# A change to a kernel

A Trainium2 kernel in raw Bass. Each change is traced through the code before it is run; then its result is given, and at the end why.

## The inputs

From the reference program:

~~~python
kernel_name = 'mk_gps_d2_gnn_r32_fb1e00'
~~~

The reference program's inputs, by name, type and shape:

~~~text
x: float32 [625, 512]
src: int32 [10000]
dst: int32 [10000]
L0_gnn_t0: float32 [1]
L0_gnn_mw1_0: float32 [512, 1024]
L0_gnn_mb1_0: float32 [1024]
L0_gnn_mlg_0: float32 [1024]
L0_gnn_mlb_0: float32 [1024]
L0_gnn_mw2_0: float32 [1024, 512]
L0_gnn_mb2_0: float32 [512]
L0_gnn_t1: float32 [1]
L0_gnn_mw1_1: float32 [512, 1024]
L0_gnn_mb1_1: float32 [1024]
L0_gnn_mlg_1: float32 [1024]
L0_gnn_mlb_1: float32 [1024]
L0_gnn_mw2_1: float32 [1024, 512]
L0_gnn_mb2_1: float32 [512]
L0_gnn_t2: float32 [1]
L0_gnn_mw1_2: float32 [512, 1024]
L0_gnn_mb1_2: float32 [1024]
L0_gnn_mlg_2: float32 [1024]
L0_gnn_mlb_2: float32 [1024]
L0_gnn_mw2_2: float32 [1024, 512]
L0_gnn_mb2_2: float32 [512]
L0_gnn_lng_1: float32 [512]
L0_gnn_lnb_1: float32 [512]
L0_gnn_lng_2: float32 [512]
L0_gnn_lnb_2: float32 [512]
L0_gnn_cw: float32 [1536, 512]
L0_gnn_cb: float32 [512]
L0_mix_qkv_w: float32 [512, 1536]
L0_mix_qkv_b: float32 [1536]
L0_mix_ln_g: float32 [512]
L0_mix_ln_b: float32 [512]
L0_mix_out_w: float32 [512, 512]
L0_mix_out_b: float32 [512]
L0_ffn_Wg: float32 [512, 8]
L0_ffn_W1: float32 [8, 512, 64]
L0_ffn_b1: float32 [8, 64]
L0_ffn_W2: float32 [8, 64, 512]
L0_ffn_b2: float32 [8, 512]
L1_gnn_W_e: float32 [8, 512, 64]
L1_gnn_W_r: float32 [8, 512, 64]
L1_gnn_a: float32 [8, 320]
L1_mix_W_qkv: float32 [1536, 512]
L1_mix_b_qkv: float32 [1536]
L1_mix_W_out: float32 [512, 512]
L1_mix_b_out: float32 [512]
L1_ffn_Wg: float32 [512, 8]
L1_ffn_bg: float32 [8]
L1_ffn_W1: float32 [8, 512, 64]
L1_ffn_b1: float32 [8, 64]
L1_ffn_W2: float32 [8, 64, 512]
L1_ffn_b2: float32 [8, 512]
L1_ffn_Ws1: float32 [512, 64]
L1_ffn_bs1: float32 [64]
L1_ffn_Ws2: float32 [64, 512]
L1_ffn_bs2: float32 [512]
~~~

## The kernel

This version passes the check below. Parts that the changes do not touch are left out, as marked.

~~~python
from contextlib import ExitStack
import concourse.bass as bass
from concourse import mybir
F32 = mybir.dt.float32
F16 = mybir.dt.float16
F32R = mybir.dt.float32r
I32 = mybir.dt.int32
U32 = mybir.dt.uint32
ALU = mybir.AluOpType
ACT = mybir.ActivationFunctionType
AX_X = mybir.AxisListType.X
RMAX = bass.bass_isa.ReduceOp.max
N, E, D = 625, 10000, 512
P = 125
NT = N // P
ET = E // P
KC = D // 128
HID = 2 * D
HC = HID // 128
H, HD = 8, 64
# ... lines 21 to 28 left out
HALF = 2 * ((N + 3) // 4)
# ... lines 30 to 39 left out
WIDE = 96
# ... lines 41 to 52 left out
        at += n
    return out, at
ROW_AT, ROW_LEN = offsets(ROWS)
COL_AT, COL_LEN = offsets(COLS)
BESIDE_EDGES = ("kT", "qT", "v1", "kn", "ctx", "oT", "y1")
BESIDE_SUMS = ("pair", "exT")
def psum_jobs():
    jobs = [(("xnT", 0, i), "act") for i in range(NT)]
# ... lines 61 to 68 stand in the diff
                           lambda i: [(("moT", i), "act")], lambda i: [(("mw", i), "dve")])
        jobs += lagged(lambda i: [(("u", l, i), "dve")], lambda i: [(("gT", l, i), "act")],
                       lambda i: [(("y", l, i), "dve")])
        jobs += [(("yT", l, i), "act") for i in range(NT)]
        jobs += lagged(lambda i: [(("cw", l, i), "dve")], lambda i: [],
                       lambda i: [(("xnT", 1, i), "act")] if l + 1 == LAYERS else [])
    jobs += [(("f0", i), "dve") for i in range(NT)]
    jobs += lagged(lambda i: [(("f0T", i), "act")], lambda i: [(("f0o", i), "dve")],
                   lambda i: [], lambda i: [(("xnT", 2, i), "act")])
    jobs += [(("hre", i), "dve") for i in range(NT)]
    jobs += [(("hrT", i), "act") for i in range(NT)]
    jobs += [((name, j), "act") for name in ("kT", "qT") for j in range(KC)]
    jobs += [(("v1", i), "dve") for i in range(NT)]
    jobs += [(("kn", j), "act") for j in range(KC)]
    jobs += [(("ctx",), "dve")]
    jobs += [(("oT", j), "act") for j in range(KC)]
    jobs += [(("y1", i), "dve") for i in range(NT)]
    for g in range(NT * H + LAG):
        if g < NT * H:
            jobs += [(("pair", g // H, g % H), "dve")]
        if g >= LAG:
            i, h = divmod(g - LAG, H)
            jobs += [(("exT", i, h), "act")]
    jobs += [(("xnT", 3, i), "act") for i in range(NT)]
# ... lines 93 to 98 stand in the diff
        for n, step in enumerate(steps):
            if 0 <= i - n < NT:
                out += step(i - n) or []
    return out
class PsumRing:
    SLOTS = 4
    def __init__(self, psum, filled, emptied):
        self.psum, self.filled_sem, self.emptied_sem = psum, filled, emptied
        self.place, self.nth, count = {}, [], {"act": 0, "dve": 0}
        self.at, self.before, last = [], [], {}
        for k, (name, who) in enumerate(psum_jobs()):
# ... lines 110 to 115 left out
            self.before.append(last.get(at))
            last[at] = k
    def slot(self, name):
        return self.psum[self.at[self.place[name]]]
    def claim(self, pe, name):
        before = self.before[self.place[name]]
        if before is not None:
            who, n = self.nth[before]
            pe.wait_ge(self.emptied_sem[who], n)
        return self.slot(name)
    def filled(self, last_matmul):
        last_matmul.then_inc(self.filled_sem, 1)
    def wait_filled(self, eng, name):
        eng.wait_ge(self.filled_sem, self.place[name] + 1)
        return self.slot(name)
    def emptied(self, last_read, name):
        last_read.then_inc(self.emptied_sem[self.nth[self.place[name]][0]], 1)
    def wait_emptied(self, eng, name):
        who, n = self.nth[self.place[name]]
        eng.wait_ge(self.emptied_sem[who], n)
class Steps:
    def __init__(self, eng, sem):
        self.eng, self.sem, self.n = eng, sem, 0
    def did(self, ins):
        ins.then_inc(self.sem, 1)
        self.n += 1
        return self.n
    def wait(self, n=None):
        self.eng.wait_ge(self.sem, self.n if n is None else n)
def build_gps(nc, a, out):
    with ExitStack() as ctx:
# ... lines 147 to 149 left out
        for at, end, name in ((0, 13824, None), (13824, 18944, "ex_low"), (18944, 29184, None),
# ... lines 151 to 157 left out
        def sig(name):
            if name not in signals:
                signals[name] = ctx.enter_context(nc.semaphore(name))
            return signals[name]
        ps = ctx.enter_context(nc.psum_tensor("ps", [128, 4096], F32))
        ring = PsumRing([ps[:, 1024 * s:1024 * (s + 1)] for s in range(4)], sig("psum_filled"),
                        {"act": sig("scalar_emptied"), "dve": sig("vector_emptied")})
        table = nc.dram_tensor("table", (N, TABLE), F32, kind="Internal").ap()
        pairs = nc.dram_tensor("pairs", (N * N, H), F32, kind="Internal").ap()
        pairs_by_src = pairs.rearrange("(i p d) h -> i p (d h)", p=P, d=N)
        x = sb("x", [P, NT, D])
        counts = sb("counts", [P, NT, 2 * HALF], F32R)
# ... lines 170 to 177 left out
        small = sb("small", [128, 64 * 16])
        xn = sb("xn", [P, NT, D])
        xnT = sb("xnT", [128, KC, N])
# ... lines 181 to 190 left out
        def sm(k, *shape, parts=P):
# ... lines 192 to 194 left out
            v = small[0:parts, 64 * k:64 * k + n]
# ... lines 196 to 215 left out
        xlT = view(23552, KC, N)
        ytmp = view(26052, D, parts=P)
        gT = view(26600, HC, N)
        rec = [view(39600, 2 * HALF), view(12800, 2 * HALF)]
        high_0, high_1, low = (
            rounded[name][0:P, :].rearrange("p (s i d) -> p s i d", s=2, i=NT)
            for name in ("high_0", "high_1", "ex_low"))
        high = [high_0, high_1, high_1]
        ex_low, exm_low = low[:, 0], low[:, 1]
        one_hot = view(20000, ONE_HOTS * N, parts=P).bitcast(F16) \
            .rearrange("p (k s n) -> p k s n", k=ONE_HOTS, s=2)
        iota16 = view(25000, 320, parts=P).bitcast(F16)[:, 0:N]
        fill = view(35540, N, parts=P)
        iotai = view(34304, N, parts=P)
# ... lines 230 to 236 left out
        raw = view(36864, NT, HALF, parts=P)
        upper = view(38500, NT, HALF, parts=P)
# ... lines 239 to 264 left out
        hrT = view(16416, KC, N)
        hrTs = view(35500, H, N)
        gs = view(18916, GATHERS, TABLE, parts=P)
        gd = view(21028, GATHERS, TABLE, parts=P)
        edge_hots = view(4220, N + 1, parts=P).bitcast(F16)[:, 0:2 * N]\
            .rearrange("p (s n) -> p s n", s=2)
        edge_iota = view(34840, 320, parts=P).bitcast(F16)[:, 0:N]
# ... lines 272 to 276 left out
        edge_iota32 = view(34200, N, parts=P)
# ... lines 278 to 282 left out
        ek = view(31384, KC, N)
        kn = view(25240, NT, D, parts=P)
        qT = view(0, KC, N)
# ... lines 286 to 288 left out
        oT = view(27840, KC, N)
        v1r = view(3100, D, parts=P)
        b1or = view(3700, D, parts=P)
        DT = N * H
        pt = [view(18916 + DT * s, DT, parts=P) for s in range(2)]
        S = view(28916, H, N, parts=P)
        exTh = view(5700, H, N, parts=P)
        otmp = view(11200, D, parts=P)
        S_low = view(11800, 2, N, parts=P)
# ... lines 298 to 302 left out
        g1T = view(16824, 2, 640)
        mv = sm(0, NT, 2)
        rstd = sm(1, NT)
        nrm2 = small[0:P, 256:336]
        rn = small[0:P, 336:416]
        tn = small[0:P, 416:496]
        pw = small[0:P, 496:536].rearrange("p (i h) -> p i h", i=NT)
        zt = small[0:P, 536:541]
# ... lines 311 to 317 stand in the diff
        idf8 = small[0:P, 664:704].rearrange("p (i h) -> p i h", i=NT)
        p12 = small[0:P, 704:724].rearrange("p (k i) -> p k i", k=4)
        io8 = small[0:P, 724:732]
        kmax = small[:, 732:736]
        ksum = small[:, 736:740]
        krec = small[:, 740:744]
        smax = small[0:P, 744:744 + 88].rearrange("p (k h) -> p k h", h=H)
        rden = small[0:P, 952:960]
        ends = small[0:P, 872:952].rearrange("p (i h s) -> p i h s", i=NT, h=H)
        e8 = small[0:P, 840:872].rearrange("p (k h) -> p k h", h=H)
# ... lines 328 to 331 left out
        def _(sp):
# ... lines 333 to 345 left out
            for i in range(NT):
                load(pairs_by_src[i].rearrange("p (h d) -> p h d", h=H),
                     fill.unsqueeze(1).to_broadcast([P, H, N]), "pairs_filled")
# ... lines 349 to 372 left out
            ring.wait_emptied(sp, ("num", LAYERS - 1, KC - 1))
# ... lines 374 to 379 left out
            for n, name in enumerate(("a_abs", "a_src", "a_dst", "a_dif")):
# ... lines 381 to 405 left out
        def _(pool):
            st = Steps(pool, sig("pool_step"))
            st.did(pool.iota(iotai, pattern=[[1, N]], base=0, channel_multiplier=0,
                             allow_small_or_imprecise_dtypes=True))
            st.did(pool.memset(ident[:, :], 0.0))
            st.wait()
            pool.affine_select(out=ident[:, :], in_=ident[:, :], compare_op=ALU.not_equal, fill=1.0,
                               base=0, pattern=[[-1, 128]],
                               channel_multiplier=1).then_inc(sig("ident_ready"), 1)
            pool.memset(fill, NO_EDGE).then_inc(sig("fill_ready"), 1)
            pool.memset(twos[:, :], 2.0).then_inc(sig("ones_ready"), 1)
# ... lines 417 to 422 stand in the diff
                for _ in range(n):
                    i = seen[0] % NT
                    seen[0] += 1
                    pool.wait_ge(sig("variance_ready"), seen[0])
                    pool.tensor_tensor(rstd[:, i:i + 1], mv[:, i, 1:2], minus_half[:, 0:1],
                                       ALU.pow).then_inc(sig("rstd_ready"), 1)
            def largest_exponent(l):
                pool.wait_ge(sig("zmax_ready"), l + 1)
                pool.partition_all_reduce(zall, zmax, 128, RMAX).then_inc(sig("zall_ready"), 1)
            def leave_exm_low(l):
                for i in range(NT):
                    pool.wait_ge(sig("exm_high"), NT * l + i + 1)
                    pool.tensor_tensor(exm_low[:, i, :], exm[:, i, :],
                                       high[l][:, 1, i, :].bitcast(F32), ALU.subtract)\
# ... lines 437 to 439 left out
            for i in range(NT):
# ... lines 441 to 443 left out
                pool.tensor_scalar(ex[:, i, :], exm[:, i, :], tcol[0:P, 0:1], None, ALU.mult)\
                    .then_inc(sig("messages_ready"), 1)
            largest_exponent(0)
            for i in range(NT):
                pool.wait_ge(sig("ex_ready"), i + 1)
                pool.tensor_tensor(exm[:, i, :], exm[:, i, :], ex[:, i, :], ALU.mult)\
                    .then_inc(sig("exm_ready"), 1)
                pool.wait_ge(sig("exm_ready"), i + 1)
                pool.tensor_tensor(ex_low[:, i, :], ex[:, i, :], high[0][:, 0, i, :].bitcast(F32),
                                   ALU.subtract).then_inc(sig("ex_low_ready"), 1)
            leave_exm_low(0)
            def norms():
                pool.wait_ge(sig("square_sums"), NT)
                pool.tensor_tensor(rn, nrm2, minus_half[:, 0:1].to_broadcast([P, 80]),
                                   ALU.pow).then_inc(sig("rnorm_ready"), 1)
            for i in range(NT):
                if i == NT - 1:
                    norms()
                pool.wait_ge(sig("k_abs"), i + 1)
                st.did(pool.tensor_tensor(k3[:, i, :], k3[:, i, :], qk[:, i, D:], ALU.mult))
# ... lines 464 to 471 stand in the diff
                    leave_exm_low(l + 1)
            rsqrt_ln(2 * NT)
            pool.iota(edge_iota32, pattern=[[1, N]], base=0, channel_multiplier=0,
                      allow_small_or_imprecise_dtypes=True).then_inc(sig("edge_iota_ready"), 1)
            pool.wait_ge(sig("table_stored"), 16 * NT)
            pool.wait_ge(sig("pairs_filled"), 16 * NT)
            def gather(k, rows, ends):
# ... lines 479 to 515 left out
            for g in range(NT * H + LAG + SUM_LAG):
                i, h = divmod(g, H)
                if i < NT:
                    pool.wait_ge(sig("larger_ready"), g + 1)
                    pool.tensor_tensor(S[:, h, :], S[:, h, :], counts[:, i, 0:N].bitcast(F32),
                                       ALU.mult).then_inc(sig("pair_weighted"), 1)
# ... lines 522 to 524 left out
        def _(pe):
            mm = pe.matmul
            def turn(name, src_of, widths, at_of=None):
                slot = ring.claim(pe, name)
                for k, n in enumerate(widths):
# ... lines 530 to 532 left out
                    last = pe.transpose(slot[0:n, at:at + rows], src, ident[0:rows, 0:rows])
                ring.filled(last)
            def product(slot, m, lhsT_of, rhs_of, ks, n, extra=None):
                for lo in range(0, n, 512):
                    hi = min(lo + 512, n)
                    for k in range(ks):
                        last = mm(slot[0:m, lo:hi], lhsT_of(k), rhs_of(k)[:, lo:hi],
                                  start=(k == 0), stop=(k == ks - 1))
                return last
# ... lines 542 to 544 left out
            for n, (lo, hi) in enumerate(CHUNKS):
                if n:
                    pe.wait_ge(sig("raw_copied"), n)
                for i in range(NT):
                    mm(ps[0:P, 512 * i:512 * i + HALF], iota16z[:, 0:P], iota16z[:, 0:HALF],
                       start=True, stop=False, skip_group_check=True)
                with pe.Fori(lo, hi) as it:
                    for k in range(ONE_HOTS):
                        pe.wait_ge(sig("one_hots_ready"), it * (2 * ONE_HOTS) + 2 * (k + 1))
                        for i in range(NT):
                            last = mm(ps[0:P, 512 * i:512 * i + HALF],
                                      one_hot[:, k, 0, P * i:P * (i + 1)],
                                      one_hot[:, k, 1, 0:HALF], start=False, stop=False,
                                      skip_group_check=True)
                        last.then_inc(sig("one_hots_used"), 1)
            pe.wait_ge(sig("raw_copied"), len(CHUNKS))
            def turn_xn(n, tiles=range(NT)):
                for i in tiles:
                    pe.wait_ge(sig("xn_ready"), NT * n + i + 1)
                    turn(("xnT", n, i), lambda k: xn[:, i, 128 * k:128 * (k + 1)], [128] * KC,
# ... lines 565 to 568 left out
            for i in range(NT):
                ring.wait_emptied(pe, ("xnT", 0, i))
                slot = ring.claim(pe, ("qk", i))
                ring.filled(product(slot, P, nodes(xnT, i), lambda k: wqkv[:, k, :], KC, 2 * D))
                slot = ring.claim(pe, ("v", i))
                ring.filled(product(slot, P, nodes(xnT, i), lambda k: wqkv[:, k, 2 * D:], KC, D))
            def head_at(h):
                return 512 * (h // 4) + WIDE * (h % 4)
            def mix0():
                pe.wait_ge(sig("kf_ready"), NT)
                pe.wait_ge(sig("va_ones"), 2)
                slot = ring.claim(pe, ("kv",))
                for h in range(H):
                    at = head_at(h)
                    for i in range(NT):
                        v0 = (HD + 1) * (H * i + h)
                        last = mm(slot[:, at:at + WIDE], kf[:, i, 128 * h:128 * (h + 1)],
                                  va[:, v0:v0 + WIDE], start=(i == 0), stop=(i == NT - 1),
                                  skip_group_check=True)
                ring.filled(last)
# ... lines 589 to 592 left out
                def attend(i):
                    slot = ring.claim(pe, ("mo", i))
                    ring.wait_emptied(pe, ("kv",))
                    ring.wait_emptied(pe, ("qfT", i))
                    for h in range(H):
                        at = head_at(h)
                        last = mm(slot[0:P, at:at + WIDE], qfT[:, i % 2, P * h:P * (h + 1)],
                                  kv[:, (HD + 1) * h:(HD + 1) * h + WIDE], start=True, stop=True,
                                  skip_group_check=True)
                    ring.filled(last)
# ... lines 603 to 606 left out
                def project(i):
                    slot = ring.claim(pe, ("mw", i))
                    ring.wait_emptied(pe, ("moT", i))
                    ring.filled(product(slot, P, lambda k: moT[:, i % 2, P * k:P * (k + 1)],
                                        lambda k: wo[:, k, :], KC, D))
                lagged(turn_q, attend, turn_out, project)
            for l in range(LAYERS):
                if l == 0:
# ... lines 615 to 632 stand in the diff
                pe.wait_ge(sig("hT_ready"), KC * (l + 1))
                hT = xlT if l else xnT
                def widen(i):
                    slot = ring.claim(pe, ("u", l, i))
                    ring.filled(product(slot, P, nodes(hT, i), lambda k: w1[:, k, :], KC, HID))
                def turn_hidden(i):
                    pe.wait_ge(sig("u_normed"), NT * l + i + 1)
                    turn(("gT", l, i), lambda k: u[:, i % 2, 128 * k:128 * (k + 1)], [128] * HC,
                         four_to_bank)
                def narrow(i):
                    slot = ring.claim(pe, ("y", l, i))
# ... lines 644 to 646 left out
                    ring.filled(product(slot, P, nodes(gT, i), lambda k: w2[:, k, :], HC, D))
# ... lines 648 to 656 left out
                def mix_layers(i):
                    slot = ring.claim(pe, ("cw", l, i))
                    ring.wait_emptied(pe, ("yT", l, i))
                    ring.filled(product(slot, P, nodes(xlT, i), lambda k: cw[:, k, :], KC, D))
# ... lines 661 to 663 left out
            for i in range(NT):
                slot = ring.claim(pe, ("f0", i))
                ring.wait_emptied(pe, ("xnT", 1, i))
                ring.filled(product(slot, P, nodes(xnT, i), lambda k: f0w1[:, k, :], KC, WP))
# ... lines 668 to 671 left out
            def out_f0(i):
                slot = ring.claim(pe, ("f0o", i))
                ring.wait_emptied(pe, ("f0T", i))
                for k in range(KC):
                    mm(slot[0:P, 0:D], fT[:, i % 2, P * k:P * (k + 1)], f0w2[:, k, :],
                       start=(k == 0), stop=False)
                ring.filled(mm(slot[0:P, 0:D], twos[:, :], f0b2, start=False, stop=True))
            lagged(turn_f0, out_f0, lambda i: None, lambda i: turn_xn(2, [i]))
            pe.wait_ge(sig("gat_loaded"), 80)
            for i in range(NT):
                slot = ring.claim(pe, ("hre", i))
                ring.wait_emptied(pe, ("xnT", 2, i))
                ring.filled(product(slot, P, nodes(xnT, i), lambda k: wer[:, k, :], KC, 2 * D))
# ... lines 685 to 689 left out
            def edge_turn(it):
                pe.wait_ge(sig("edge_hots_ready"), it + 1)
                for i in range(NT):
                    for s in range(2):
                        at = 512 * (i // 4) + P * (i % 4)
                        last = mm(turned[0:P, at:at + P], edge_hots[:, s, P * i:P * (i + 1)],
                                  edge_ident[:, s, :], start=(s == 0), stop=(s == 1))
                last.then_inc(sig("edge_turned"), 1)
# ... lines 698 to 700 left out
                for b, n in ((0, 256), (1, 256 + H)):
                    for i in range(NT):
                        last = mm(product_at[0:P, 512 * b:512 * b + n], hotsT[:, i, :],
                                  hr[:, i, 256 * b:256 * b + n], start=(i == 0),
                                  stop=(i == NT - 1))
                last.then_inc(sig("edge_product"), 1)
# ... lines 707 to 714 left out
            for n in range(2 * KC):
                name, lo, j = (("kT", D), ("qT", 0))[n // KC] + (n % KC,)
                slot = ring.claim(pe, (name, j))
                ring.filled(product(
                    slot, 128, lambda k: wqkv1[:, k, lo + 128 * j:lo + 128 * (j + 1)],
                    lambda k: xnT[:, k, :], KC, N))
                edge_turns(n + 2, n + 3)
            def value(i):
                slot = ring.claim(pe, ("v1", i))
                ring.filled(product(slot, P, nodes(xnT, i), lambda k: wqkv1[:, k, 2 * D:], KC, D))
            def mix1_project(i):
                slot = ring.claim(pe, ("y1", i))
                ring.filled(product(slot, P, nodes(oT, i), lambda k: wo1[:, k, :], KC, D))
# ... lines 728 to 738 left out
            slot = ring.claim(pe, ("ctx",))
            ring.wait_emptied(pe, ("kn", KC - 1))
            ring.wait_emptied(pe, ("v1", NT - 1))
            for j in range(KC):
                for i in range(NT):
                    last = mm(slot[:, 128 * j:128 * (j + 1)], kn[:, i, 128 * j:128 * (j + 1)],
                              v1[:, i, 128 * j:128 * (j + 1)], start=(i == 0),
                              stop=(i == NT - 1), skip_group_check=True)
            ring.filled(last)
            edge_turns(13, 14)
            ring.wait_emptied(pe, ("ctx",))
            for j in range(KC):
                slot = ring.claim(pe, ("oT", j))
                ring.filled(product(slot, 128, lambda k: ctxb[:, j, :],
                                    lambda k: qT[:, j, :], 1, N))
# ... lines 754 to 764 left out
            for g in range(NT * H + LAG + TURNED_LAG):
                i, h = divmod(g, H)
                if i < NT:
                    slot = ring.claim(pe, ("pair", i, h))
                    ring.filled(product(slot, P, lambda k: hrTs[:, h, P * i:P * (i + 1)],
                                        lambda k: hrT[:, h // 2, :], 1, N))
                i, h = divmod(g - LAG, H)
# ... lines 772 to 775 left out
                i, h = divmod(g - LAG - TURNED_LAG, H)
                if 0 <= i < NT:
# ... lines 778 to 781 left out
                    for k in range(NT):
                        v0 = (HD + 1) * (H * k + h)
                        last = mm(sums[0:P, at:at + WIDE], exTh[:, h, P * k:P * (k + 1)],
                                  hea[:, v0:v0 + WIDE], start=(k == 0), stop=(k == NT - 1),
                                  skip_group_check=True)
                    last.then_inc(sig("head_summed"), 1)
# ... lines 788 to 790 left out
            for i in range(NT):
                slot = ring.claim(pe, ("f1", i))
                ring.wait_emptied(pe, ("xnT", 3, i))
                ring.filled(product(slot, P, nodes(xnT, i), lambda k: f1w[:, k, :], KC, WP))
# ... lines 795 to 799 left out
            def out_f1(i):
                slot = ring.claim(pe, ("f1o", i))
                ring.wait_emptied(pe, ("f1T", i))
                for k in range(KC):
                    mm(slot[0:P, 0:D], g1T[:, i % 2, P * k:P * (k + 1)], f1w2[:, k, :],
                       start=(k == 0), stop=False)
                ring.filled(mm(slot[0:P, 0:D], g1T[0:KX, i % 2, 512:512 + P], f1w3,
# ... lines 807 to 809 left out
        def _(act):
# ... lines 811 to 832 left out
            def copy_counts(n):
# ... lines 834 to 836 left out
                act.activation(raw, ps[0:P, 0:512 * NT].rearrange("p (i n) -> p i n", i=NT)
                               [:, :, 0:HALF], ACT.Copy).then_inc(sig("raw_copied"), 1)
# ... lines 839 to 876 left out
            ring.wait_filled(act, ("num", 0, KC - 1))
# ... lines 878 to 893 left out
            def mo_turned(i):
# ... lines 895 to 897 left out
                for k in range(KC):
                    last = act.activation(moT[:, i % 2, P * k:P * (k + 1)],
# ... lines 900 to 904 left out
            for l in range(LAYERS):
                for i in range(NT):
                    slot = ring.wait_filled(act, ("gT", l, i))
                    for k in range(HC):
                        at = four_to_bank(k)
                        last = act.activation(gT[:, k, P * i:P * (i + 1)], slot[:, at:at + P],
# ... lines 911 to 983 left out
            for g in range(NT * H + LAG):
                if g >= LAG:
                    i, h = divmod(g - LAG, H)
# ... lines 987 to 989 left out
                    ring.emptied(copy(exTh[:, h, :].rearrange("p (k n) -> p k n", k=NT),
                                      slot[0:P, 0:NT * 128].rearrange("p (k n) -> p k n", k=NT)
                                      [:, :, 0:P]), ("exT", i, h))
                i, h = divmod(g, H)
# ... lines 994 to 1005 left out
            for i in range(NT):
# ... lines 1007 to 1010 left out
                ring.emptied(copy(g1T[0:HD + H + 1, i % 2, 512:512 + P],
                                  slot[0:HD + H + 1, 512:512 + P]), ("f1T", i))
        @block.vector
        def _(v):
            st = Steps(v, sig("vector_step"))
            TT, TS, STT = v.tensor_tensor, v.tensor_scalar, v.scalar_tensor_tensor
            lns, lns_done = [0], [0]
            def ln_stats(parts):
                i = lns[0] % NT
                lns[0] += 1
                for n, part in enumerate(parts):
                    st.did(v.bn_stats(stat[:, 12 * i + 6 * n:12 * i + 6 * (n + 1)], part))
# ... lines 1023 to 1025 left out
                TS(mv[:, i, 1:2], mv[:, i, 1:2], LN_EPS, None, ALU.add)\
                    .then_inc(sig("variance_ready"), 1)
            def ln_apply(dst, src):
# ... lines 1029 to 1031 left out
                return TS(dst, src, mv[:, i, 0:1], rstd[:, i:i + 1], ALU.subtract, ALU.mult)
# ... lines 1033 to 1050 left out
            st.did(STT(out=pairf, in0=srcf, scalar=float(N), in1=dstf, op0=ALU.mult, op1=ALU.add))
            st.wait()
            st.did(v.tensor_copy(pairi[:, :], pairf))
            st.did(TS(above, dstf, float(HALF), None, ALU.is_ge))
            st.wait()
            st.did(STT(out=dstm, in0=above, scalar=-float(HALF), in1=dstf, op0=ALU.mult,
                       op1=ALU.add))
            st.did(TS(dstw, above, PACK - 1, 1.0, ALU.mult, ALU.add))
            st.wait()
            def one_hots(k, t):
                TS(one_hot[:, k, 0, :], iota16, srcf[:, t], None, ALU.is_equal)\
                    .then_inc(sig("one_hots_ready"), 1)
                TS(one_hot[:, k, 1, 0:HALF], iota16[:, 0:HALF], dstm[:, t], dstw[:, t],
                   ALU.is_equal, ALU.mult)\
# ... lines 1065 to 1074 left out
            def messages(l, i):
                st.did(TS(exm[:, i, :], (xl if l else xn)[:, i, :], 0.0, 1e-7, ALU.max, ALU.add))
                st.wait()
                st.did(TS(ex[:, i, :], exm[:, i, :], tcol[0:P, l:l + 1], None, ALU.mult))
                st.wait()
                st.did(v.reduce_max(zt[:, i:i + 1], ex[:, i, :], AX_X))
            def largest_exponent(l):
# ... lines 1082 to 1084 left out
                TS(zneg, zall, -1.0, HEADROOM, ALU.mult, ALU.add).then_inc(sig("zneg_ready"), 1)
            def weigh(l, i):
                v.wait_ge(sig("ex_ready"), NT * l + i + 1)
                TT(exm[:, i, :], exm[:, i, :], ex[:, i, :], ALU.mult).then_inc(sig("exm_ready"), 1)
                v.wait_ge(sig("exm_ready"), NT * l + i + 1)
                TT(ex_low[:, i, :], ex[:, i, :], high[l][:, 0, i, :].bitcast(F32),
                   ALU.subtract).then_inc(sig("ex_low_ready"), 1)
            lower, higher = counts[:, :, 0:HALF], counts[:, :, HALF:]
            def unpack(n):
                v.wait_ge(sig("raw_copied"), n + 1)
                st.did(TS(upper, raw, 1 / PACK, (1 - PACK / 2) / PACK, ALU.mult, ALU.add))
                st.wait()
                st.did(TS(upper, upper, 1.5 * 2 ** 23, -1.5 * 2 ** 23, ALU.add, ALU.add))
                st.wait()
                st.did(STT(out=raw, in0=upper, scalar=-PACK, in1=raw, op0=ALU.mult, op1=ALU.add))
# ... lines 1100 to 1105 left out
                st.did(TT(higher, higher.bitcast(F32), upper, ALU.add))
                st.wait()
                last = TT(lower, lower.bitcast(F32), raw, ALU.add)
                last.then_inc(sig("unpacked" if n + 1 < len(CHUNKS) else "counts_ready"), 1)
# ... lines 1110 to 1134 left out
            for i in range(NT):
                slot = ring.wait_filled(v, ("qk", i))
                ring.emptied(TT(qk[:, i, :], slot[0:P, :], qkvr[:, 0:2 * D], ALU.add), ("qk", i))
                slot = ring.wait_filled(v, ("v", i))
                ring.emptied(TT(va4[:, i, :, 0:HD],
# ... lines 1140 to 1143 left out
                    squares(i - 1)
            squares(NT - 1)
            v.wait_ge(sig("square_sums"), NT)
            v.wait_ge(sig("rnorm_ready"), 1)
            TT(tn, nrm2, rn, ALU.mult).then_inc(sig("norms_ready"), 1)
            for s, name in ((1, "scaled_k"), (0, "scaled_q")):
                for i in range(NT):
                    TT(th[:, i, D * s:D * (s + 1)].rearrange("p (g e) -> p g e", e=HD),
# ... lines 1152 to 1175 stand in the diff
                o = f[:, i, :].rearrange("p (h c e) -> p h c e", h=H, c=2)
                b = m[:, i, :].rearrange("p (h e) -> p h e", h=H).unsqueeze(2)\
                    .to_broadcast([P, H, 2, HD])
                return TT(o, o, b, ALU.mult)
            v.wait_ge(sig("k_cubed"), NT)
# ... lines 1181 to 1188 stand in the diff
            st.wait()
            for i in range(NT):
                v.wait_ge(sig("q_logs"), i + 1)
                TT(q2[:, i, :].rearrange("p (h e) -> p h e", h=H),
                   q2[:, i, :].rearrange("p (h e) -> p h e", h=H),
                   pw[:, i, :].unsqueeze(2).to_broadcast([P, H, HD]),
                   ALU.mult).then_inc(sig("q_powers"), 1)
# ... lines 1196 to 1199 left out
            def divide_heads(dst, slot, eps):
                s = heads(slot)
                r = rden[:, 0:H].rearrange("p (b h) -> p b h", b=2)
                st.did(TS(r, s[:, :, :, HD], eps, None, ALU.add))
                st.wait()
                st.did(v.reciprocal(r, r))
                st.wait()
                return TT(dst.rearrange("p (b h e) -> p b h e", b=2, h=4), s[:, :, :, 0:HD],
                          r.unsqueeze(3).to_broadcast([P, 2, 4, HD]), ALU.mult)
            def attended(i):
# ... lines 1210 to 1212 left out
                ring.emptied(divide_heads(mo[:, i % 2, :], slot, 1e-6), ("mo", i))
# ... lines 1214 to 1216 left out
            def add_to_x(name, i):
                slot = ring.wait_filled(v, name)
                ring.emptied(TT(x[:, i, :], x[:, i, :], slot[0:P, 0:D], ALU.add), name)
            lagged(attended, lambda i: None, lambda i: add_to_x(("mw", i), i))
            v.wait_ge(sig("bias_loaded"), 32)
            ring.wait_emptied(v, ("mw", NT - 1))
            for n in range(2):
                st.did(TT(x[:, :, :], x[:, :, :],
                          biasr[:, D * n:D * (n + 1)].unsqueeze(1).to_broadcast([P, NT, D]),
                          ALU.add))
# ... lines 1227 to 1234 stand in the diff
                    v.wait_ge(sig("lng_loaded"), 32 * l)
                for i in range(NT + 2):
                    j = i - 2
                    if i < NT:
                        if i >= 2:
                            ring.wait_filled(v, ("gT", l, i - 2))
                        slot = ring.wait_filled(v, ("u", l, i))
                        ring.emptied(TT(u[:, i % 2, :], slot[0:P, :], b1r, ALU.add), ("u", l, i))
                        ring.wait_emptied(v, ("u", l, i))
                        ln_stats([u[:, i % 2, 0:D], u[:, i % 2, D:HID]])
                    if j >= 0:
# ... lines 1246 to 1249 left out
                        ring.emptied(TT(y, slot[0:P, 0:D], b2r, ALU.add), ("y", l, j))
# ... lines 1251 to 1255 left out
                    if j >= 0:
                        if l:
                            st.did(ln_apply(y, y))
                            st.wait()
                            st.did(TT(y, y, lngr, ALU.mult))
                            st.wait()
                            st.did(TT(y, y, lnbr, ALU.add))
# ... lines 1263 to 1284 left out
            for i in range(NT):
                slot = ring.wait_filled(v, ("f0", i))
                st.did(v.tensor_copy(lg8[:, i, :], slot[0:P, 512:512 + H]))
                ring.emptied(v.tensor_copy(fh[:, i, :], slot[0:P, 0:D]), ("f0", i))
# ... lines 1289 to 1292 left out
            def two_weights(gap, exp):
                TT(p12[:, 1, :], top8[:, :, 1], top8[:, :, 0], ALU.subtract)\
                    .then_inc(sig(gap), 1)
                v.wait_ge(sig(exp), 1)
                st.did(TS(p12[:, 2, :], p12[:, 0, :], 1.0, None, ALU.add))
                st.wait()
                st.did(v.reciprocal(p12[:, 2, :], p12[:, 2, :]))
                st.wait()
                st.did(TT(p12[:, 0, :], p12[:, 0, :], p12[:, 2, :], ALU.mult))
# ... lines 1302 to 1304 left out
            for i in range(NT):
                st.did(STT(out=fg1[:, i, :], in0=fh[:, i, :], scalar=p12[:, 2, i:i + 1],
                           in1=f0b1r, op0=ALU.mult, op1=ALU.add))
                STT(out=fg2[:, i, :], in0=fh[:, i, :], scalar=p12[:, 0, i:i + 1],
                    in1=f0b1r, op0=ALU.mult, op1=ALU.add).then_inc(sig("f0_in"), 1)
            for i in range(NT):
                v.wait_ge(sig("f0_gelu"), 2 * (i + 1))
                TT(fg1[:, i, :], fg1[:, i, :], fg2[:, i, :], ALU.add).then_inc(sig("fg_ready"), 1)
# ... lines 1313 to 1325 left out
            for i in range(NT):
# ... lines 1327 to 1329 left out
                ring.emptied(v.tensor_copy(hr[:, i, 0:D], slot[0:P, D:2 * D]), ("hre", i))
# ... lines 1331 to 1333 left out
                for n, t in ((2, he_i), (1, he_i),
                             (3, hr[:, i, 0:D].rearrange("p (h e) -> p h e", h=H))):
                    st.did(TT(tmp[:, n - 1, :].rearrange("p (h e) -> p h e", h=H), t,
                              ar[:, n, :].rearrange("p (h e) -> p h e", h=H), ALU.mult))
# ... lines 1338 to 1341 left out
                st.did(TT(tmp[:, 0, :], tmp[:, 0, :], tmp[:, 2, :], ALU.subtract))
# ... lines 1343 to 1347 left out
                st.did(TT(ends[:, i, :, 0], hr[:, i, D:D + H], hr[:, i, D + H:], ALU.add))
                st.wait()
                st.did(TS(ends[:, i, :, 1], ends[:, i, :, 0], 0.2, None, ALU.mult))
            ring.wait_emptied(v, ("hrT", NT - 1))
            st.wait()
            for h in range(H):
                half = slice(HD * (h % 2), HD * (h % 2 + 1))
                ins = TS(hrTs[half, h, :], hrT[half, h // 2, :],
                         col("a_prd", h // 2, HD * (h % 2), HD * (h % 2 + 1)),
                         col("a_difT", h // 2, HD * (h % 2), HD * (h % 2 + 1)), ALU.mult, ALU.add)
            ins.then_inc(sig("hrTs_ready"), 1)
            def k_largest(*js):
                for j in js:
# ... lines 1361 to 1363 left out
            def values(*tiles):
                for i in tiles:
                    slot = ring.wait_filled(v, ("v1", i))
                    ring.emptied(TT(v1[:, i, :], slot[0:P, 0:D], v1r, ALU.add), ("v1", i))
            def context():
                st.did(v.memset(ctxb, 0.0))
                v.wait_ge(sig("ek_ready"), KC)
                st.did(v.reciprocal(krec, ksum))
                st.wait()
                slot = ring.wait_filled(v, ("ctx",))
                for j in range(KC):
                    for g in range(2):
                        r = slice(HD * g, HD * (g + 1))
                        last = TS(ctxb[r, j, HD * g:HD * (g + 1)],
                                  slot[r, 128 * j + HD * g:128 * j + HD * (g + 1)],
                                  krec[r, j:j + 1], None, ALU.mult)
                ring.emptied(last, ("ctx",))
            def mix1_out(*tiles):
                for i in tiles:
                    slot = ring.wait_filled(v, ("y1", i))
                    st.did(TT(x[:, i, :], x[:, i, :], b1or, ALU.add))
                    st.wait()
                    ring.emptied(TT(x[:, i, :], x[:, i, :], slot[0:P, 0:D], ALU.add), ("y1", i))
# ... lines 1387 to 1390 left out
            def difference(k, landed):
                v.wait_ge(sig(f"gathered_{k}"), landed)
                TT(difs[k], gd[:, k, 0:D], gs[:, k, 0:D], ALU.subtract)\
                    .then_inc(sig("differences"), 1)
                TT(e8[:, k, :], gd[:, k, D:D + H], gs[:, k, D:D + H], ALU.subtract)\
                    .then_inc(sig("gat_ends"), 1)
            def edge_one_hots(it):
# ... lines 1398 to 1401 left out
                TS(edge_hots[:, 0, :], edge_iota, edge_dstf[:, t], None, ALU.is_equal)\
                    .then_inc(sig("gat_step"), 1)
                TS(edge_hots[:, 1, :], edge_iota, edge_srcf[:, t], None, ALU.is_equal)\
                    .then_inc(sig("edge_hots_ready"), 1)
            def score(k, t, number, ends_number, sent):
                v.wait_ge(sig("abs_ready"), number)
                TT(difs[k], difs[k], ar[:, 0, :], ALU.mult)\
# ... lines 1409 to 1422 left out
                TT(sc[:, k, :], sc[:, k, :], e, ALU.add).then_inc(sig("scores_ready"), 1)
# ... lines 1424 to 1538 left out
            for i in range(NT):
# ... lines 1540 to 1549 left out
                STT(out=h3, in0=h3, scalar=0.0, in1=comb.unsqueeze(2).to_broadcast([P, H, HD]),
                    op0=ALU.max, op1=ALU.mult).then_inc(sig("g1_ready"), 1)
# ... lines 1552 to 1601 left out
~~~

## The check

Each version is built for the chip and then run in the instruction-level simulator with its race detector on. The run must end, and the outputs must be finite and agree with the reference within bounds. A version can fail by a data race, a semaphore race, a deadlock, NaN or inf, wrong values, a read of memory that it has not written, or a refusal by the build. The simulator fills memory that was never written with NaN and refuses most reads of bytes that still belong to an earlier tile.

## Change 1, to the kernel above

~~~diff
--- before.py
+++ after.py
@@ -61,8 +61,7 @@
     for i in range(NT):
         jobs += [(("qk", i), "dve"), (("v", i), "dve")]
     for l in range(LAYERS):
-        for j in range(KC):
-            jobs += [(("den", l, j), "dve"), (("num", l, j), "dve")]
+        jobs += [((name, l, j), "dve") for name, j in edge_sums(l)]
         if l == 0:
             jobs += [(("kv",), "dve")]
             jobs += lagged(lambda i: [(("qfT", i), "act")], lambda i: [(("mo", i), "dve")],
@@ -93,6 +92,14 @@
     jobs += [(("f1", i), "dve") for i in range(NT)]
     jobs += lagged(lambda i: [(("f1T", i), "act")], lambda i: [(("f1o", i), "dve")])
     return jobs
+def edge_sums(l):
+    order = []
+    for js in ((0, 1), (2, 3)) if l == 0 else (range(KC),):
+        order += [("den", js[0])]
+        for j in js[1:]:
+            order += [("den", j), ("num", j - 1)]
+        order += [("num", js[-1])]
+    return order
 def lagged(*steps):
     out = []
     for i in range(NT + len(steps) - 1):
@@ -311,7 +318,8 @@
         zmax = small[:, 543:544]
         zall = small[:, 541:542]
         zneg = small[:, 542:543]
-        minus_half = small[0:P, 960:1024]
+        minus_half = small[0:P, 960:961]
+        minus_one = small[:, 961:962]
         lg8 = small[0:P, 544:584].rearrange("p (i h) -> p i h", i=NT)
         top8 = small[0:P, 584:624].rearrange("p (i h) -> p i h", i=NT)
         idx8 = small[0:P, 624:664].bitcast(U32).rearrange("p (i h) -> p i h", i=NT)
@@ -417,6 +425,7 @@
             pool.iota(io8, pattern=[[1, H]], base=0, channel_multiplier=0,
                       allow_small_or_imprecise_dtypes=True).then_inc(sig("ones_ready"), 1)
             st.did(pool.memset(minus_half, -0.5))
+            st.did(pool.memset(minus_one, -1.0))
             st.wait()
             seen = [0]
             def rsqrt_ln(n=1):
@@ -464,8 +473,17 @@
                 st.wait()
                 pool.tensor_tensor(k3[:, i, :], k3[:, i, :], qk[:, i, D:], ALU.mult)\
                     .then_inc(sig("k_cubed"), 1)
+            def invert_den(l):
+                for j in range(KC):
+                    ring.wait_emptied(pool, ("den", l, j))
+                    pool.tensor_tensor(rec[j % 2], rec[j % 2],
+                                       minus_one.to_broadcast([128, 2 * HALF]), ALU.pow)\
+                        .then_inc(sig("den_inverted"), 1)
+            invert_den(0)
             rsqrt_ln(NT)
             for l in range(LAYERS):
+                if l:
+                    invert_den(l)
                 lagged(lambda i: rsqrt_ln(), lambda i: None, lambda i: rsqrt_ln() if l else None)
                 if l + 1 < LAYERS:
                     largest_exponent(l + 1)
@@ -615,18 +633,18 @@
                     pe.wait_ge(sig("counts_ready"), 1)
                 pe.wait_ge(sig("ex_low_ready"), NT * (l + 1))
                 pe.wait_ge(sig("exm_low_ready"), NT * (l + 1))
-                for j in range(KC):
-                    for n, (name, low) in enumerate((("den", ex_low), ("num", exm_low))):
-                        slot = ring.claim(pe, (name, l, j))
-                        for b in range(2):
-                            for part in (high[l][:, n], low):
-                                for i in range(NT):
-                                    last = mm(slot[:, 512 * b:512 * b + HALF],
-                                              part[:, i, 128 * j:128 * (j + 1)],
-                                              counts[:, i, HALF * b:HALF * (b + 1)],
-                                              start=(part is not low and i == 0),
-                                              stop=(part is low and i == NT - 1))
-                        ring.filled(last)
+                for name, j in edge_sums(l):
+                    n, low = {"den": (0, ex_low), "num": (1, exm_low)}[name]
+                    slot = ring.claim(pe, (name, l, j))
+                    for b in range(2):
+                        for part in (high[l][:, n], low):
+                            for i in range(NT):
+                                last = mm(slot[:, 512 * b:512 * b + HALF],
+                                          part[:, i, 128 * j:128 * (j + 1)],
+                                          counts[:, i, HALF * b:HALF * (b + 1)],
+                                          start=(part is not low and i == 0),
+                                          stop=(part is low and i == NT - 1))
+                    ring.filled(last)
                 if l == 0:
                     mix0()
                 pe.wait_ge(sig("w1_loaded"), 16 * (l + 1))
@@ -1152,24 +1170,27 @@
                        qk[:, i, D * s:D * (s + 1)].rearrange("p (g e) -> p g e", e=HD),
                        rn[:, 16 * i + H * s:16 * i + H * (s + 1)].unsqueeze(2)
                        .to_broadcast([P, H, HD]), ALU.mult).then_inc(sig(name), 1)
-            def aggregate(l, j):
-                xT, r = (xlT if l else xnT), rec[j % 2]
-                r2 = r.rearrange("p (b n) -> p b n", b=2)
-                def halves(slot):
-                    return slot.rearrange("p (b n) -> p b n", b=2)[:, :, 0:HALF]
-                slot = ring.wait_filled(v, ("den", l, j))
-                if KC * l + j >= 2:
-                    ring.wait_emptied(v, ("num", *divmod(KC * l + j - 2, KC)))
-                st.did(TS(r2, halves(slot), 1e-37, None, ALU.max))
-                st.wait()
-                ring.emptied(v.reciprocal(r, r), ("den", l, j))
-                ring.wait_emptied(v, ("den", l, j))
-                slot = ring.wait_filled(v, ("num", l, j))
-                ring.emptied(TT(r2, r2, halves(slot), ALU.mult), ("num", l, j))
-                ring.wait_emptied(v, ("num", l, j))
-                TT(xT[:, j, :], xT[:, j, :], r[:, 0:N], ALU.add).then_inc(sig("hT_ready"), 1)
-            aggregate(0, 0)
-            aggregate(0, 1)
+            def aggregate(l, *js):
+                xT = xlT if l else xnT
+                def halves(t):
+                    return t.rearrange("p (b n) -> p b n", b=2)[:, :, 0:HALF]
+                for j in (*js, None):
+                    if j is not None:
+                        slot = ring.wait_filled(v, ("den", l, j))
+                        if KC * l + j >= 2:
+                            v.wait_ge(sig("hT_ready"), KC * l + j - 1)
+                        ring.emptied(TS(rec[j % 2].rearrange("p (b n) -> p b n", b=2),
+                                        halves(slot), 1e-37, None, ALU.max), ("den", l, j))
+                    k = js[-1] if j is None else j - 1
+                    if k in js:
+                        r2 = rec[k % 2].rearrange("p (b n) -> p b n", b=2)
+                        v.wait_ge(sig("den_inverted"), KC * l + k + 1)
+                        slot = ring.wait_filled(v, ("num", l, k))
+                        ring.emptied(TT(r2, r2, halves(slot), ALU.mult), ("num", l, k))
+                        ring.wait_emptied(v, ("num", l, k))
+                        TT(xT[:, k, :], xT[:, k, :], rec[k % 2][:, 0:N], ALU.add)\
+                            .then_inc(sig("hT_ready"), 1)
+            aggregate(0, 0, 1)
             v.wait_ge(sig("tanh_norm"), 1)
             st.did(TS(pw, pw, 1.5, 0.75, ALU.mult, ALU.add))
             def feature(f, m, i):
@@ -1181,8 +1202,7 @@
             for i in range(NT):
                 v.wait_ge(sig("k_angles"), 2 * (i + 1))
                 feature(kf, k3, i).then_inc(sig("kf_ready"), 1)
-            aggregate(0, 2)
-            aggregate(0, 3)
+            aggregate(0, 2, 3)
             slot = ring.wait_filled(v, ("kv",))
             ring.emptied(TS(kv[:, 0:H * (HD + 1)].rearrange("p (b h e) -> p b h e", b=2, h=4),
                             heads(slot, 128), 1.0 / N, None, ALU.mult), ("kv",))
@@ -1227,8 +1247,7 @@
                 st.wait()
             for l in range(LAYERS):
                 if l:
-                    for j in range(KC):
-                        aggregate(l, j)
+                    aggregate(l, *range(KC))
                 v.wait_ge(sig("b1_loaded"), 16 * (l + 1))
                 v.wait_ge(sig("b2_loaded"), 16 * (l + 1))
                 if l:
~~~

### Trace

1. Hunks in order.
- `psum_jobs`: the per-layer den/num jobs now come from `edge_sums(l)`.
- `edge_sums`: groups (0,1),(2,3) for l=0 and 0..3 for every later l.
- `minus_half` shrinks to column 960 of `small`; new `minus_one` is column 961 on 128 partitions.
- Pool: a memset of `minus_one` ahead of the existing `st.wait()`.
- Pool: `invert_den`, waits on `("den", l, j)` emptied, raises `rec[j % 2]` to -1, increments `den_inverted`. It is called after the `k_cubed` loop, and again at the head of every later l.
- PE: same matmuls, issued in `edge_sums` order.
- Vector: `aggregate(l, *js)` drops the reciprocal, waits on `hT_ready` and `den_inverted`; calls become (0,0,1), (0,2,3), and (l,0..3) for every later l.

2. Job order. l=0 gives den0, den1, num0, num1, den2, den3, num2, num3. l=1 gives den0, den1, num0, den2, num1, den3, num2, num3. PE walks the same function, so `place[name] + 1` equals the fill count at each `ring.filled`.

3. Vector emptying order, which must equal the order behind `nth`.
- aggregate(0,0,1): j=0 empties den0, and k=-1 is not in js. j=1 empties den1, then k=0 empties num0. j=None gives k=1 and empties num1.
- aggregate(0,2,3): j=2 empties den2; k=1 is not in (2,3). j=3 empties den3, then num2. None empties num3.
- aggregate(1,0..3): den0, den1, num0, den2, num1, den3, num2, num3.
All three match step 2, and every later l goes as l=1 does, so every `vector_emptied` threshold names the read it means.

4. Are reuses of `rec` ordered? `rec[0]` is 39600..40228 and `rec[1]` 12800..13428, each 2·314=628 columns. TS for j=2, l=0 waits `hT_ready >= 1`, the completed add of j=0. j=3 waits 2. At l=1, j=0 waits 3 (the add of j=2), j=1 waits 4, j=2 waits 5 and j=3 waits 6. In aggregate(1), the add of k=0 is issued in trip j=1, ahead of the j=2 wait for 5, and k=1 is issued in trip j=2, ahead of the j=3 wait for 6. Each wait is met by an earlier instruction.

5. Vector to Pool and back. The TS carries the emptied increment, and Pool's `ring.wait_emptied(pool, ("den", l, j))` sees its completion. The pow increments `den_inverted`; Vector waits `KC * l + k + 1`: 1..4, then 5..8, then 9..12. Pool increments in j order. The multiply follows, then `ring.wait_emptied(v, ("num", l, k))` before the add. The next Pool write to that buffer comes after the next TS, itself behind `hT_ready`. Removed waits: the reciprocal's `st.wait()` and `wait_emptied(v, den)` are covered by Pool's wait and `den_inverted`; the old num(j-2) wait is replaced by a stronger one.

6. Is everything Pool reads written? The TS fills both halves, 314 columns each, hence all 628. `halves(slot)` takes 314 columns from each 512-column bank, which are those the matmuls write. `minus_one` is written on 128 partitions, and `st.wait()` covers the latest count. `minus_half` is printed only as `[:, 0:1]`, so one column suffices; hidden uses cannot be checked.

7. Operand legality. Pool touches only SBUF here; GpSimd cannot reach PSUM by the Trainium skill's PSUM page, and the PSUM read stays in Vector's TS. Shapes are [128,628] against a [128,1] broadcast, the form `norms()` already uses. Each Q7 core keeps to its own partitions, and the inputs come through waits.

8. Values. The floor 1e-37 gives about 1e37 under pow, inside fp32. Where den is 0 from no edges, num is 0 and the product is 0. A normal den gives its reciprocal within pow's rounding.

9. Deadlock at l=0. Vector in aggregate(0,0,1) needs `den_inverted` 1 and 2. Pool reaches them after the whole `k_cubed` loop, which needs `k_abs` 1..5 and `square_sums`. Vector cannot have passed `rnorm_ready` without `norms()`, which sits before trip NT-1, so `k_abs` 1..4 came earlier. Only `k_abs` 5 remains, and no printed line makes it depend on the aggregates. Then Pool at j=2 waits den(0,2) emptied; Vector gets there after `tanh_norm`, `k_cubed` and `k_angles`. The multiply that raises `k_cubed` to NT is issued before `invert_den(0)` starts and needs nothing from it, so no loop arises.

10. PE side. With a ring distance of 4 (placement lines are left out), den2 needs den0, den3 needs den1, num2 needs num0 and num3 needs num1. Vector supplies all four in aggregate(0,0,1). kv then needs den2 and `kf_ready`; the features precede aggregate(0,2,3), whose sums PE issues before `mix0()`. At l=1, den2 follows three entries and its predecessor lies four jobs back, already emptied in order; num1 reuses den0's slot, num2 reuses num0's. No claim needs a later job.

11. Does Scalar's `ring.wait_filled(act, ("num", 0, KC - 1))` now close a cycle? num3 still needs num1 emptied, which now needs Pool and so `k_abs` 5. That wait would have to stand before `k_abs` 5 in Scalar's stream. Those lines are left out; `k_abs` 1..4 are forced before `rnorm_ready`, and the fifth normally belongs to the same loop. In each layer num(l,3) is also still the last of the den and num entries, so the meaning of this wait and that of SP's wait hold.

12. Pool neighbours. `rsqrt_ln(NT)` now stands behind `invert_den(0)`. Its variances would cause a cycle only if Vector produced and awaited them before den(0,3). The printed Vector lines between `k_cubed` and aggregate(0,2,3) contain no `ln_stats`. At l=1, `invert_den(1)` comes after `leave_exm_low(1)`, which PE needs before den(1,0), and before the rsqrts of u, which Vector needs only after the aggregates. The order fits.

13. Early write of `rec[1]`. It can now happen before num(l,0) is filled. PE has already waited for all `ex_low` and `exm_low`, and the operands of num are the `rounded` tensors and `counts`. From the printed views no live reader of 12800..13428 remains.

14. Weighing. No printed line yields a race, a wrong count or unwritten data. The riskiest access is Pool's in-place pow on `rec`, closed by `ring.wait_emptied(pool, ("den", l, j))` and `v.wait_ge(sig("den_inverted"), KC * l + k + 1)`. The remaining doubt is the hidden place of Scalar's wait in step 11, a possible deadlock. The forecast is a pass.

Verdict before the run: it passes the check (chance of passing: 82 in 100).

### Result

The version passed the check.

## Why change 1 passed

A near version failed with a data race:

~~~text
PsumBankConflict: PSUM bank conflict (core 0): DVE READ(ps) and the earlier PE WRITE(ps) both use PSUM bank 0, partitions 0-31, and nothing orders them: the earlier instruction is PE instruction #605 and engine DVE is only synchronized with PE instructions through #555.
Prior Instruction I-1145 :  PE Matmult out=[dt.float32@ps_set:[[4096, 128], [1, 314]]] in=[dt.float32r@counts_set+2512:[[3140, 125], [1, 314]], dt.float32r@ex_low_set+4864:[[5120, 125], [1, 128]]] start_tensor_calc=False stop_tensor_calc=True tile_size=(128, 128) tile_position=(0, 0) 
[cut]
~~~

From that version to this one:

~~~diff
--- before.py
+++ after.py
@@ -62,6 +62,5 @@
         jobs += [(("qk", i), "dve"), (("v", i), "dve")]
     for l in range(LAYERS):
-        for j in range(KC):
-            jobs += [(("den", l, j), "dve"), (("num", l, j), "dve")]
+        jobs += [((name, l, j), "dve") for name, j in edge_sums(l)]
         if l == 0:
             jobs += [(("kv",), "dve")]
@@ -94,4 +93,12 @@
     jobs += lagged(lambda i: [(("f1T", i), "act")], lambda i: [(("f1o", i), "dve")])
     return jobs
+def edge_sums(l):
+    order = []
+    for js in ((0, 1), (2, 3)) if l == 0 else (range(KC),):
+        order += [("den", js[0])]
+        for j in js[1:]:
+            order += [("den", j), ("num", j - 1)]
+        order += [("num", js[-1])]
+    return order
 def lagged(*steps):
     out = []
@@ -627,16 +634,16 @@
                 pe.wait_ge(sig("ex_low_ready"), NT * (l + 1))
                 pe.wait_ge(sig("exm_low_ready"), NT * (l + 1))
-                for j in range(KC):
-                    for n, (name, low) in enumerate((("den", ex_low), ("num", exm_low))):
-                        slot = ring.claim(pe, (name, l, j))
-                        for b in range(2):
-                            for part in (high[l][:, n], low):
-                                for i in range(NT):
-                                    last = mm(slot[:, 512 * b:512 * b + HALF],
-                                              part[:, i, 128 * j:128 * (j + 1)],
-                                              counts[:, i, HALF * b:HALF * (b + 1)],
-                                              start=(part is not low and i == 0),
-                                              stop=(part is low and i == NT - 1))
-                        ring.filled(last)
+                for name, j in edge_sums(l):
+                    n, low = {"den": (0, ex_low), "num": (1, exm_low)}[name]
+                    slot = ring.claim(pe, (name, l, j))
+                    for b in range(2):
+                        for part in (high[l][:, n], low):
+                            for i in range(NT):
+                                last = mm(slot[:, 512 * b:512 * b + HALF],
+                                          part[:, i, 128 * j:128 * (j + 1)],
+                                          counts[:, i, HALF * b:HALF * (b + 1)],
+                                          start=(part is not low and i == 0),
+                                          stop=(part is low and i == NT - 1))
+                    ring.filled(last)
                 if l == 0:
                     mix0()
~~~

`claim` and `wait_emptied` wait for a count from `self.nth`, built from `psum_jobs()`. The code's rule is that the n-th emptying by an engine must be that of the n-th job listed for it. `aggregate` empties den0, den1, num0, num1, and `jobs += [((name, l, j), "dve") for name, j in edge_sums(l)]` lists that order. PE fills in the same order.

The near version had the same `aggregate` but listed and filled den0, num0, den1, num1, den2, num2. The claim for num2 waits for num0's count, the second emptying of the layer, and the second actual emptying is den1's. PE can therefore overwrite num0's slot while Vector still has to read it.

The message fits. `ex_low_set+4864` is 9·512+256, the exm_low part at i=4, j=2, and `counts_set+2512` is i=4 of the first half. That is the tenth matmul of num2. Vector had waited as far as den1's fill; num1 (20), den2 (20) and ten more make 50, which is #605 minus #555. The message does not print the Vector instruction; the read of num0 in layer 0 is likely. The ring's placement line is left out, but a distance of four jobs fits bank 0.

The trace in hindsight. The forecast was right. Step 3 decided it, with step 2: it compared Vector's emptying order with `edge_sums` for the three calls of l=0 and l=1 and concluded that "every `vector_emptied` threshold names the read it means". The near version breaks exactly that match. Recounted, the `hT_ready` thresholds (1, 2, then 3 to 10), the 628 columns and the `den_inverted` values 1 to 12 hold.

Step 10 rested on a ring distance of 4 and step 11 on Scalar's left-out lines. Step 6 left hidden uses of `minus_half` open, and steps 9, 12 and 13 had only the printed lines. The pass settles, for the simulator, the deadlock doubt of step 11 and the buffer doubts of steps 6 and 13. It says nothing about the chip.

To carry over. When a change reorders the reads that release slots of a counted ring, write out the consumer's release order and compare it entry by entry with the job list behind the wait counts and with the producer's fill order.
